# A change to a kernel

A Trainium2 kernel in raw Bass for eight cores. Each change is traced through the code before it is run; then its result is given, and at the end why.

## The inputs

From the reference program:

~~~python
kernel_name = 'mk_sandwich_d1_jaxref_2048_5f0d7f'
def setup_inputs(seed: int = 0):
    np.random.seed(seed)
    _w = jnp.asarray
    def _L0_attn_setup():
        import jax, jax.numpy as jnp
        import numpy as np
        import math
        D = 256
        N = 2048
        B = 8
        N_PLUS_1 = 2048
        key = jax.random.key(seed)
        k1, k2, k3, k4, k5 = jax.random.split(key, 5)
        scale = 1.0 / math.sqrt(D)
        return {'Z_in': jax.random.normal(k1, (B, D + 1, N), dtype=jnp.float32), 'A_l': jax.random.normal(k2, (D, D), dtype=jnp.float32) * scale, 'r_l': jax.random.normal(k3, (1,), dtype=jnp.float32), 'B_l': jax.random.normal(k4, (D, D), dtype=jnp.float32) * scale, 'C_l': jax.random.normal(k5, (D, D), dtype=jnp.float32) * scale}
    _L0_attn_in = _L0_attn_setup()
    def _L0_ffn_setup():
        import jax, jax.numpy as jnp
        import numpy as np
        HIDDEN = 2048
        INTER = 5632
        B, S = (2, 2048)
        def _ternary(key, shape):
            return jax.random.randint(key, shape, -1, 2).astype(jnp.float32)
        key = jax.random.key(seed)
        ks = jax.random.split(key, 7)
        x = jax.random.normal(ks[0], (B, S, HIDDEN), dtype=jnp.float32)
        gate_w = _ternary(ks[1], (INTER, HIDDEN))
        up_w = _ternary(ks[2], (INTER, HIDDEN))
        down_w = _ternary(ks[3], (HIDDEN, INTER))
        gate_s = jax.random.uniform(ks[4], (INTER,), minval=0.01, maxval=0.1, dtype=jnp.float32)
        up_s = jax.random.uniform(ks[5], (INTER,), minval=0.01, maxval=0.1, dtype=jnp.float32)
        down_s = jax.random.uniform(ks[6], (HIDDEN,), minval=0.01, maxval=0.1, dtype=jnp.float32)
        return {'x': x, 'gate_w': gate_w, 'up_w': up_w, 'down_w': down_w, 'gate_s': gate_s, 'up_s': up_s, 'down_s': down_s}
    _L0_ffn_in = _L0_ffn_setup()
    _d = {
        "L0_attn_Z_in": _L0_attn_in["Z_in"],
        "L0_attn_A_l": _L0_attn_in["A_l"],
        "L0_attn_r_l": _L0_attn_in["r_l"],
        "L0_attn_B_l": _L0_attn_in["B_l"],
        "L0_attn_C_l": _L0_attn_in["C_l"],
        "L0_ffn_gate_w": _L0_ffn_in["gate_w"],
        "L0_ffn_up_w": _L0_ffn_in["up_w"],
        "L0_ffn_down_w": _L0_ffn_in["down_w"],
        "L0_ffn_gate_s": _L0_ffn_in["gate_s"],
        "L0_ffn_up_s": _L0_ffn_in["up_s"],
        "L0_ffn_down_s": _L0_ffn_in["down_s"],
    }
    _x0 = _d["L0_attn_Z_in"]
    _d["L0_attn_Z_in"] = jax.random.normal(jax.random.fold_in(jax.random.key(seed), 1), (4, 2048, 2048), dtype=_x0.dtype)
    del _x0
    return _d
~~~

## The kernel

This version passes the check below. Parts that the changes do not touch are left out, as marked.

~~~python
from contextlib import ExitStack
import numpy as np
import ml_dtypes
import concourse.bass as bass
import concourse.mybir as mybir
from concourse.bass_utils import run_bass_kernel_spmd
F32 = mybir.dt.float32
BF16 = mybir.dt.bfloat16
AF = mybir.ActivationFunctionType
ALU = mybir.AluOpType
AX = mybir.AxisListType
P = 128
D = 2048
R = 1024
DT = R // P
NT = D // P
MQ = 512
NQ = D // MQ
J = 256
# ... lines 20 to 23 left out
ORD = [2, 3, 0, 1, 4, 5, 6, 7]
# ... lines 25 to 33 left out
B11, B21, B12, B22, T1, T2, T4 = range(7)
T3 = B12
PROD = {1: (A11, B11), 2: (A12, B21), 3: (S4, B22), 4: (A22, T4),
# ... lines 37 to 39 left out
def build_nc():
# ... lines 41 to 43 left out
    t_xtop = nc.dram_tensor("xtop", [J, D], F32, kind="ExternalInput")
    t_bc = nc.dram_tensor("bc", [P, 3, 2, J], F32, kind="ExternalInput")
    t_cpk = nc.dram_tensor("cpk", [P, C_N], F32, kind="ExternalInput")
    t_idm = nc.dram_tensor("idm", [P, 2, P], BF16, kind="ExternalInput")
# ... lines 48 to 54 left out
    def sb(name, shape, dtype=F32, stack=glob):
        return stack.enter_context(nc.sbuf_tensor(name, shape, dtype))
    cpk = sb("cpks", [P, C_N])
    idm = sb("idms", [P, 2, P], BF16)
# ... lines 59 to 71 left out
    sS = sb("sS", [P, DT])
# ... lines 73 to 102 left out
    ((vp, lc, pc), (stg,), (hdn, tmp)) = views(
        28672,
        [("vp", [P, 2, D], F32), ("lc", [P, 2, D], BF16),
         ("pc", [P, D], BF16)],
        [("stg", [P, 3, 2, J], F32)],
        [("hdn", [P, HS, R], BF16), ("tmp", [P, 4, MQ], F32)])
    ((_, bcb, amixb, gT, Xn, V, _, att),
     (bop, _, acch, stage, dT),
     (x1r, junk, _, accl), (_, dwm)) = views(
        122880,
        [("padA", [P, 32768 // 4], F32),
         ("bcb", [P, 2, 2, J], BF16), ("amixb", [P, 2, J], BF16),
         ("gT", [P, 2, J], BF16),
         ("Xn", [P, 2, D], BF16), ("V", [P, 2, D], BF16),
         ("padD", [P, 4096 // 4], F32), ("att", [P, NT, D], BF16)],
        [("bop", [P, 7, 8, MQ], BF16), ("padH", [P, 4, R], F32),
# ... lines 119 to 121 left out
         ("padE", [P, 20480 // 4], F32), ("accl", [P, 2, 4, R], F32)],
        [("padG", [P, 110592 // 4], F32), ("dwm", [P, 2, 2, 2, MQ], BF16)])
    ((_, xT, xr), (wr, ws, sg, dwr, dS), (_, dwl), (_, dsB)) = views(
        70656,
        [("padB", [P, 24576 // 4], F32), ("xT", [P, 3, NT, P], BF16),
         ("xr", [P, 4, D], F32)],
        [("wr", [P, WS, 4, R], BF16), ("ws", [P, 2, 2, R], BF16),
         ("sg", [P, 4, MQ], BF16), ("dwr", [P, 2, 6, 2, MQ], BF16),
         ("dS", [P, 3, 3, MQ], BF16)],
        [("padF", [P, 36864 // 4], F32), ("dwl", [P, 6, 2, 2, MQ], BF16)],
        [("padC", [P, 16384 // 4], F32), ("dsB", [P, D], F32)])
# ... lines 133 to 141 stand in the diff
    d_bc, d_idm, d_cpk, d_amx = sem("d_bc"), sem("d_idm"), sem("d_cpk"), sem("d_amx")
    d_xl = [sem(f"d_xl{s}") for s in range(4)]
    d_sp = [sem(f"d_sp{i}") for i in range(DT)]
    d_w = [[sem(f"d_w{s}") for s in range(WS)]] * 2
    d_dw = [sem(f"d_dw{j}") for j in range(2)]
    d_dl = [sem(f"d_dl{j}") for j in range(2)]
    d_c, d_cl = sem("d_c"), sem("d_cl")
# ... lines 149 to 162 stand in the diff
    v_p, v_sc, v_vw, v_bw, v_st6, v_st7 = (sem(n) for n in (
        "v_p", "v_sc", "v_vw", "v_bw", "v_st6", "v_st7"))
# ... lines 165 to 172 stand in the diff
    def att_by(n):
        on_a = sum(p in ATT_A[q] for q in range(4) for p in range(8)
                   if 8 * q + p <= n)
        if n % 8 in ATT_A[n // 8]:
            return a_att, on_a
        return v_att, n + 1 - on_a + (n == 31)
    def pair_bank(n):
        q, p = n // 8, n % 8
        return (4, 6, 0)[n % 3 if q < 2 else (p + 1) % 2]
    MIX = [(0, 0), (0, 1), (0, 2), (1, 0), (1, 1), (0, 3), (1, 2), (1, 3)]
    MIX += [(i, q) for i in range(2, DT) for q in range(NQ)]
    MIX_N = {t: k + 1 for k, t in enumerate(MIX)}
# ... lines 185 to 234 left out
    STEPS = ((A11, B11), (A12, B21), (S2, T2), (S1, T1), (S3, T3), (S4, B22),
# ... lines 236 to 248 left out
    def sync(e):
        def load_x(i):
            dt = ORD[i]
# ... lines 252 to 254 left out
        def store_x1(i):
            dt = ORD[i]
            e.wait_ge(v_x1, i + 1)
            e.dma_start(t_y.ap()[dt * P:(dt + 1) * P, :],
                        xr[:, i % 4, :]).then_inc(d_sp[i], 16)
        for k, (lo, hi) in enumerate([(0, R), (R, D)]):
            for jt in range(2):
                e.dma_start(xr[:, 2 + jt, lo:hi],
                            t_xtop.ap()[jt * P:(jt + 1) * P, lo:hi]).then_inc(
                                d_xt[jt][k], 16)
        e.wait_ge(d_xt[0][1], 16)
        load_x(0)
        e.dma_start(idm[:, :, :], t_idm.ap()).then_inc(d_idm, 16)
# ... lines 268 to 282 stand in the diff
        e.wait_ge(p_p, pn(NM - 1, 3))
        e.wait_ge(d_sp[6], 16)
        e.dma_start(x1r[:, 0, :], t_y.ap()[6 * P:7 * P, :]).then_inc(d_xo6, 16)
        e.wait_ge(d_c, 16 * UNITS)
        e.dma_start(accl[:, 0, :, :],
                    t_c21.ap().rearrange("t p c -> p t c")).then_inc(d_cl, 16)
        e.wait_ge(d_sp[7], 16)
        e.dma_start(x1r[:, 1, :], t_y.ap()[7 * P:8 * P, :]).then_inc(d_xo7, 16)
        for k in range(2):
            e.wait_ge(v_st6, k + 1)
# ... lines 293 to 302 left out
    def gpsimd(e):
# ... lines 304 to 331 left out
        e.wait_ge(a_lnf, 6)
        load_dw(0, 0, 0)
        load_dw(0, 0, 1)
        for m in range(2, NM):
# ... lines 336 to 338 left out
            if b:
                if n < 2:
                    if u == 0:
                        e.wait_ge(d_sp[6], 16)
                        e.wait_ge(a_lnf, 7)
# ... lines 344 to 374 left out
        for tt in range(6):
            e.wait_ge(a_nrm, tt + 1)
            e.wait_ge(d_sp[ORD.index(tt)], 16)
            e.dma_start(halves(t_y.ap()[tt * P:(tt + 1) * P, :]), row(tt),
                        accum_op=ALU.add).then_inc(d_ya, 16)
    def tensor(e):
        def idle(n):
            for _ in range(n):
                e.matmul(ps[:, 3, :], att[:, NT - 1, 0:P],
                         att[:, NT - 1, 0:MQ], start=True, stop=True)
        def v_mm(q, banks):
            if q == 0:
                e.wait_ge(a_g, 2)
                e.wait_ge(v_xn, 1)
                e.wait_ge(a_xn, 1)
            elif q == 1:
                e.wait_ge(v_xn, 4)
                e.wait_ge(a_xn, 4)
# ... lines 393 to 401 stand in the diff
                        ps[:, banks[jt], :], gT[:, kt, jt * P:(jt + 1) * P],
                        Xn[:, kt, q * MQ:(q + 1) * MQ],
                        start=(kt == 0), stop=(kt == 1))
                t.then_inc(p_v, 1)
        def score_mm(q, nt):
            n = 8 * q + nt // 2
            bk = pair_bank(n) + nt % 2
            if nt == 0:
                e.wait_ge(a_v, q + 1)
                e.wait_ge(v_v, q + 1)
            if q == 0 and nt % 4 == 0:
                e.wait_ge(v_xn, nt // 4 + 1)
# ... lines 414 to 423 stand in the diff
                    ps[:, bk, :], Xn[:, jt, nt * P:(nt + 1) * P],
                    V[:, jt, q * MQ:(q + 1) * MQ],
                    start=(jt == 0), stop=(jt == 1))
            if nt % 2 == 1:
                t.then_inc(p_s, 1)
# ... lines 429 to 437 stand in the diff
                elif k == 3:
                    e.wait_ge(v_v, 4)
                else:
                    e.wait_ge(*att_by(14))
# ... lines 442 to 448 stand in the diff
                t.then_inc(p_m, 1)
        def t0(i, q):
            for nt in range(NT):
                t0_mm(i, q, nt)
# ... lines 453 to 483 stand in the diff
                for jt in range(2):
                    t = e.matmul(o, Xn[:, jt, nt * P:(nt + 1) * P],
# ... lines 486 to 507 stand in the diff
                    ps[:, bk, :],
                    wr[:, m, gi * 2 + ht // 8, (ht % 8) * P:(ht % 8 + 1) * P],
                    bop[:, (B11, B21, B12, B22)[2 * h + ht // 8], ht % 8, :],
                    start=(ht == 0), stop=(ht == HT - 1))
            t.then_inc(p_pl, 1)
        def product(m, k):
            a_bk, b_bk = banks_of(m)
            bk = {2: 5, 5: b_bk, 3: b_bk}.get(k, a_bk)
            wk, bs = PROD[k]
# ... lines 517 to 530 stand in the diff
                e.wait_ge(v_ws, wn(m, 2))
                e.wait_ge(a_c, cn(m, 1))
                if m == 2:
# ... lines 534 to 540 stand in the diff
                    e.wait_ge(a_s, sn(m, 0))
            elif k == 7:
                e.wait_ge(v_ws, wn(m, 3))
                e.wait_ge(a_c, cn(m, 6))
                if m == 2:
                    e.wait_ge(v_t3, 1)
            elif k == 4:
                e.wait_ge(a_c, cn(m, 7))
                if m == 2:
                    e.wait_ge(v_ts, 12)
# ... lines 551 to 553 left out
            for c in range(8):
                t = e.matmul(
                    ps[:, bk, :], w_at(m, wk)[:, c * P:(c + 1) * P],
                    bop[:, bs, c, :], start=(k in (1, 2, 5) and c == 0),
                    stop=(c == 7), skip_group_check=(k not in (1, 2)))
            t.then_inc(p_p, 1)
        def down_step(u, k):
            b, j, tp = u // 4, u % 4 // 2, u % 2
            first = j == 0 and tp == 0
            if k == 0:
# ... lines 564 to 569 left out
                else:
                    e.wait_ge(a_s, 5)
# ... lines 572 to 587 left out
            for z in range(2):
                lo = (2 * tp + z) * P
                for p in range(3):
# ... lines 591 to 595 left out
                    else:
                        lhs = dS[:, (S1, S2, S4).index(ka), p, :]
                    if kb in (B11, B12):
                        rhs = dwr[:, j, 2 * p, kb // B12, :]
                    elif kb in (B21, B22):
                        rhs = dwr[:, j, 2 * p + 1, kb // B22, :]
                    else:
                        rhs = dT[:, (T1, T2, T4).index(kb), p, :]
                    at = lo + (MQ if ka in (A21, A22) else 0)
                    t = e.matmul(
                        ps[:, 2 * (k % 2) + z, :], lhs[:, at:at + P], rhs,
# ... lines 607 to 609 left out
        def down_mm(tt, gi, hc, bk):
            return e.matmul(
                ps[:, bk, :], hdn[:, gi % HS, tt * P:(tt + 1) * P],
                dw_row(gi, hc),
                start=(gi == BASE[LB]), stop=(gi == IT - 1))
        def down_needs(gi, tt):
            e.wait_ge(v_h, hn(gi, tt // 4))
            if tt == 0 and gi == BASE[LB]:
                e.wait_ge(d_dl[0], 96)
            if tt == 0 and gi == IT - 2:
                e.wait_ge(d_dl[1], 32)
        e.wait_ge(v_idle, 1)
        e.wait_ge(d_xt[0][0], 16)
        idle(17)
# ... lines 624 to 630 stand in the diff
        idle(8)
        v_mm(0, (0, 1))
        for nt in range(NT):
            score_mm(0, nt)
            if nt == 11:
                v_mm(1, (2, 3))
        for nt in range(NT):
            score_mm(1, nt)
            if nt == 11:
                v_mm(2, (2, 3))
        def spread(i, q, lo, nt):
            if nt < lo:
                return
            at = -(-(nt - lo) * NT // (NT - lo))
            to = -(-(nt + 1 - lo) * NT // (NT - lo))
            for k in range(at, to):
                t0_mm(i, q, k)
        for nt in range(NT):
# ... lines 649 to 657 stand in the diff
            score_mm(3, nt)
# ... lines 659 to 667 stand in the diff
        t0(1, 2)
        t0(1, 3)
# ... lines 670 to 706 stand in the diff
        plain(0, 1, 1, 1)
        e.wait_ge(a_s, 2)
        plain(1, 0, 1, 2)
        e.wait_ge(v_h, 2)
        plain(1, 1, 1, 3)
        for m in range(2, NM):
            u = unit(m)
            for k, (mm, kk) in enumerate(((m, 6), (m, 5), (m, 7), (m + 1, 1),
                                          (m, 4), (m + 1, 2), (m, 3))):
                if mm < NM and (m < NM - 1 or kk > 4):
# ... lines 717 to 732 left out
        for tt in range(1, DT):
            for hc in range(4):
                bk = 4 * (tt % 2) + hc
# ... lines 736 to 743 left out
                for gi in range(BASE[LB], IT):
                    if tt == 4 and hc == 0:
                        down_needs(gi, tt)
                    t = down_mm(tt, gi, hc, bk)
                t.then_inc(p_d, 1)
    def vector(e):
# ... lines 750 to 755 left out
        def chunk(i, c):
            if c == 0:
                e.wait_ge(d_xl[i % 4], 16 * (i // 4 + 1))
                if i > 0:
                    e.wait_ge(v_nmu, i)
            e.bn_stats(bn6[:, c, :],
                       xr[:, i % 4, c * MQ:(c + 1) * MQ]).then_inc(v_st, 1)
        def ends(i):
            dt = ORD[i]
            e.wait_ge(v_st, 4 * i + 4)
            mine(e.bn_aggr(mv1[:, dt, :],
                           bn6[:, :, :].rearrange("p a b -> p (a b)")))
            settle()
            e.tensor_scalar_mul(nmu1[:, dt:dt + 1], mv1[:, dt, 0:1],
                                -1.0).then_inc(v_nmu, 1)
            mine(e.tensor_scalar(e1[:, dt:dt + 1], mv1[:, dt, 1:2], EPS, EPS,
                                 ALU.add, ALU.mult))
            rl = cpk[:, C_RL:C_RL + 1]
            if dt < 2:
                if i == 2:
                    e.wait_ge(d_cpk, 16)
                e.wait_ge(a_sd, i - 1)
                mine(e.tensor_tensor(
                    sS[:, dt:dt + 1], sd1[:, dt:dt + 1],
                    cpk[:, C_OM + dt:C_OM + dt + 1], ALU.mult))
                settle()
                e.scalar_tensor_tensor(
                    sS[:, dt:dt + 1], cpk[:, C_MK + dt:C_MK + dt + 1], rl,
                    sS[:, dt:dt + 1], ALU.mult, ALU.add).then_inc(v_ss, 1)
            else:
                if i == 0:
                    e.wait_ge(d_cpk, 16)
                e.tensor_tensor(
                    sS[:, dt:dt + 1], cpk[:, C_MK + dt:C_MK + dt + 1], rl,
                    ALU.mult).then_inc(v_ss, 1)
        def v_out(q, banks):
            e.wait_ge(p_v, 2 * q + 2)
            e.tensor_copy(V[:, 1, q * MQ:(q + 1) * MQ],
                          ps[:, banks[1], :]).then_inc(v_v, 1)
        def att_out(n):
            q, p = n // 8, n % 8
            if p in ATT_A[q]:
                return
            bk = pair_bank(n)
            e.wait_ge(p_s, n + 1)
            e.tensor_scalar_max(
                att[:, 2 * p:2 * p + 2, q * MQ:(q + 1) * MQ],
                ps[:, bk:bk + 2, :], 0.0).then_inc(v_att, 1)
            if n == 31:
                e.wait_ge(v_att, att_by(n)[1] - 1)
                e.tensor_scalar(att[:, NT - 1, D - 1:D], att[:, NT - 1, D - 1:D],
# ... lines 807 to 817 stand in the diff
        def epi(i, q):
            dt, k = ORD[i], MIX_N[(i, q)]
            qs = slice(q * MQ, (q + 1) * MQ)
            e.wait_ge(p_m, k)
            if q == 0:
                e.wait_ge(v_ss, i + 1)
                if i == 0:
                    e.wait_ge(a_amx, 1)
# ... lines 826 to 832 stand in the diff
            dt = ORD[i]
            c = slice(dt, dt + 1)
            e.wait_ge(v_epi, MIX_N[(i, 3)])
            mine(e.reduce_sum(m1s[:, c], nacc[:, dt, :], AX.X))
            settle()
            mine(e.scalar_tensor_tensor(
                va[:, c], m1s[:, c], -1.0 / (D * D), m1s[:, c],
                ALU.mult, ALU.mult))
        def norm_a_var(i):
            dt = ORD[i]
            c = slice(dt, dt + 1)
            e.wait_ge(a_sq1, SQ1_N[(i, 1)])
            mine(e.reduce_sum(q1s[:, c], sq1[:, dt, :], AX.X))
            settle()
            e.scalar_tensor_tensor(
                va[:, c], q1s[:, c], 1.0 / D, va[:, c],
                ALU.mult, ALU.add).then_inc(v_va, 1)
        def x1(i):
            dt = ORD[i]
            c = slice(dt, dt + 1)
            e.wait_ge(a_rn, i + 1)
            e.scalar_tensor_tensor(
                xr[:, i % 4, :], vp[:, i % 2, :], rN[:, c], xr[:, i % 4, :],
                ALU.mult, ALU.add, accum_out=s2a[:, c]).then_inc(v_x1, 1)
        def norm_b(i):
            dt = ORD[i]
            c = slice(dt, dt + 1)
            e.wait_ge(v_x1, i + 1)
            mine(e.scalar_tensor_tensor(
                vb[:, c], s2a[:, c], -1.0 / (D * D), s2a[:, c],
                ALU.mult, ALU.mult))
            mine(e.scalar_tensor_tensor(
                cN[:, c], m1s[:, c], -1.0 / D, rN[:, c], ALU.mult, ALU.mult))
            e.wait_ge(v_own, own[0] - 1)
            e.wait_ge(a_sq2, i + 1)
            e.scalar_tensor_tensor(
                vb[:, c], q2a[:, c], 1.0 / D, vb[:, c],
                ALU.mult, ALU.add).then_inc(v_vb, 1)
            e.wait_ge(a_r2, i + 1)
# ... lines 872 to 889 stand in the diff
                    e.wait_ge(v_ts, 3 * (i - 4) + k)
                e.tensor_tensor(
                    bop[:, out, :, o:o + P], bop[:, in0, :, o:o + P],
                    bop[:, in1, :, o:o + P], ALU.subtract).then_inc(v_ts, 1)
        def gated(gi, h, q, src):
            if gi < HS:
                e.wait_ge(v_x1, min(7 + gi // 4, 8))
            else:
                e.wait_ge(p_d, 28 * (blk_of(gi - HS) + 1))
            e.wait_ge(a_s, sn(gi, h))
            e.scalar_tensor_tensor(
                hdn[:, gi % HS, h * MQ:(h + 1) * MQ], src,
# ... lines 902 to 919 left out
        def join(m, k):
            a_bk, b_bk = banks_of(m)
            slot = (cn(m, {2: 1, 7: 7, 3: 6}[k]) - 1) % 4
            bk = 5 if k == 2 else b_bk
            e.wait_ge(p_p, pn(m, 5 if k == 7 else k))
            e.wait_ge(a_c, cn(m, {2: 1, 7: 7, 3: 6}[k]))
            e.tensor_tensor(tmp[:, slot, :], tmp[:, slot, :], ps[:, bk, :],
# ... lines 927 to 948 left out
        def hd_sums(b, p):
# ... lines 950 to 952 left out
            if p == 0:
                if b == 0:
                    e.wait_ge(d_sp[7], 16)
                    e.wait_ge(a_lnf, 8)
# ... lines 957 to 969 left out
        def down_out(u, k):
# ... lines 971 to 975 left out
            src = ps[:, 2 * (k % 2):2 * (k % 2) + 2, :]
            e.wait_ge(p_d, 7 * u + k + 1)
            if b == 0 and k in (0, 2, 3):
                e.tensor_copy(dst, src).then_inc(v_a, 1)
            else:
# ... lines 981 to 984 left out
                e.tensor_tensor(dst, dst, src, ALU.add).then_inc(v_a, 1)
        e.memset(eps_c[:, :], EPS).then_inc(v_eps, 1)
        e.memset(att[:, NT - 1, 0:MQ], 0.0).then_inc(v_idle, 1)
# ... lines 988 to 1002 left out
        for q in range(NQ):
            qs = slice(q * MQ, (q + 1) * MQ)
            e.tensor_scalar(Xn[:, 0, qs], xr[:, 2, qs], mvx[:, 0, 0:1],
# ... lines 1006 to 1008 left out
        for p in range(8):
            att_out(p)
            if p == 1:
                chunk(0, 0)
            elif p == 3:
                chunk(0, 1)
            elif p == 5:
                v_out(1, (2, 3))
            elif p == 6:
                chunk(0, 2)
        for p in range(8):
            att_out(8 + p)
            if p == 0:
                chunk(0, 3)
            elif p == 1:
                ends(0)
            elif p == 5:
                v_out(2, (2, 3))
                chunk(1, 0)
# ... lines 1028 to 1034 stand in the diff
            elif p == 2:
                chunk(1, 3)
            elif p == 3:
                ends(1)
            elif p == 4:
                v_out(3, (2, 3))
            elif p == 5:
                chunk(2, 0)
            elif p == 6:
                chunk(2, 1)
        for p in range(8):
            att_out(24 + p)
# ... lines 1047 to 1053 stand in the diff
            elif p == 3:
                chunk(2, 3)
                ends(2)
            elif p == 4:
                chunk(3, 0)
            elif p == 5:
                chunk(3, 1)
            elif p == 6:
                chunk(3, 2)
            else:
                chunk(3, 3)
                ends(3)
        xt_out(2)
        epi(0, 2)
        epi(1, 0)
        epi(1, 1)
        epi(0, 3)
        norm_a_sum(0)
        norm_a_var(0)
        x1(0)
        epi(1, 2)
        norm_b(0)
# ... lines 1076 to 1113 stand in the diff
            w_sum(2, k)
        for gi in range(2):
            e.wait_ge(p_pl, 7 + gi)
            gated(gi, 1, 2 + gi, ps[:, 2 + gi, :])
        e.tensor_tensor(bop[:, T3, :, :], bop[:, B22, :, :], bop[:, B12, :, :],
                        ALU.subtract).then_inc(v_t3, 1)
        for m in range(2, NM):
            b, u = blk_of(m), unit(m)
            n = m - BASE[b]
            more = m + 1 < NM
            if n == 0:
# ... lines 1125 to 1142 left out
            if more:
                if m % 2:
                    e.wait_ge(p_p, pn(m, 4))
                    gated(2 * (m // 2) + 1, 0, 2, ps[:, banks_of(m)[0], :])
# ... lines 1147 to 1162 left out
        gated(IT - 1, 0, 2, ps[:, banks_of(NM - 1)[0], :])
        join(NM - 1, 3)
        def part(tt, k):
# ... lines 1166 to 1170 left out
            e.tensor_tensor(at, at, ps[:, 4 * (tt % 2) + k, :],
# ... lines 1172 to 1206 left out
        e.tensor_tensor(first, first, ps[:, 0:4, :], ALU.add).then_inc(v_a, 1)
# ... lines 1208 to 1244 left out
    def scalar(e):
# ... lines 1246 to 1251 left out
        def v_out(q, banks):
            e.wait_ge(p_v, 2 * q + 1)
            e.copy(V[:, 0, q * MQ:(q + 1) * MQ],
                   ps[:, banks[0], :]).then_inc(a_v, 1)
        def att_out(n):
            q, p = n // 8, n % 8
            if p not in ATT_A[q]:
                return
            bk = pair_bank(n)
            e.wait_ge(p_s, n + 1)
            e.activation(att[:, 2 * p:2 * p + 2, q * MQ:(q + 1) * MQ],
                         ps[:, bk:bk + 2, :], AF.Relu).then_inc(a_att, 1)
        def cast(i, half):
            dt = ORD[i]
# ... lines 1266 to 1273 stand in the diff
            c = slice(ORD[i], ORD[i] + 1)
            e.wait_ge(v_nmu, i + 1)
            mine(e.activation(lnt1[:, c], mv1[:, ORD[i], 1:2], AF.Ln,
                              bias=eps_c[:, :]))
            settle()
# ... lines 1279 to 1289 stand in the diff
            dt = ORD[i]
# ... lines 1291 to 1297 stand in the diff
        def norm_a(i):
            c = slice(ORD[i], ORD[i] + 1)
            e.wait_ge(v_va, i + 1)
            mine(e.activation(lnA[:, c], va[:, c], AF.Ln, bias=e1[:, c]))
            settle()
            e.activation(rN[:, c], lnA[:, c], AF.Exp,
                         scale=-0.5).then_inc(a_rn, 1)
        def square2(i):
            c = slice(ORD[i], ORD[i] + 1)
            e.wait_ge(v_x1, i + 1)
            e.wait_ge(a_sq1, SQ1_N[(i, 1)])
            e.activation(lc[:, i % 2, :], xr[:, i % 4, :], AF.Square,
                         accum_out=q2a[:, c]).then_inc(a_sq2, 1)
        def norm_b(i):
            c = slice(ORD[i], ORD[i] + 1)
            e.wait_ge(v_vb, i + 1)
            mine(e.activation(lnB[:, c], vb[:, c], AF.Ln, bias=eps_c[:, :]))
            settle()
            e.activation(r2[:, c], lnB[:, c], AF.Exp,
                         scale=-0.5).then_inc(a_r2, 1)
# ... lines 1318 to 1330 stand in the diff
                    e.wait_ge(v_h, 1 + gi)
            elif gi < 4:
                if q >= 2:
                    e.wait_ge(v_h, q + 1)
            else:
                e.wait_ge(v_h, hn(gi - 2, h))
            e.activation(sg[:, q, :], src, AF.Silu,
                         scale=cpk[:, C_GS + gi:C_GS + gi + 1]).then_inc(a_s, 1)
        def take(m, k):
            c = cn(m, k) - 1
            bk = banks_of(m)[0]
            e.wait_ge(p_p, pn(m, k))
            if c >= 4:
                m0, k0 = 2 + (c - 4) // 3, (2, 3, 7)[(c - 4) % 3]
                li, h = LI_H[k0]
                gi = 2 * (m0 // 2) + li
                e.wait_ge(*((v_h, hn(gi, h)) if m0 % 2 else (a_s, sn(gi, h))))
            e.copy(tmp[:, c % 4, :], ps[:, bk, :]).then_inc(a_c, 1)
        def joined(m, k):
            if m % 2 == 0:
                li, h = LI_H[k]
                slot = (cn(m, {2: 1, 7: 7, 3: 6}[k]) - 1) % 4
                e.wait_ge(v_j, jn(m, k))
                silu(2 * (m // 2) + li, h, 2 * li + h, tmp[:, slot, :])
        e.wait_ge(v_eps, 1)
# ... lines 1356 to 1362 stand in the diff
        e.activation(rx[:, :], lnx[:, :], AF.Exp, scale=-0.5).then_inc(a_rx, 1)
        e.wait_ge(a_rx, 1)
        e.wait_ge(v_nb, 1)
        for q in range(NQ):
            qs = slice(q * MQ, (q + 1) * MQ)
            e.activation(Xn[:, 1, qs], xr[:, 3, qs], AF.Identity,
                         scale=rx[:, 1:2], bias=nbx[:, :]).then_inc(a_xn, 1)
        v_out(0, (0, 1))
        for p in range(8):
            att_out(p)
            if p == 5:
                v_out(1, (2, 3))
        for p in range(8):
            att_out(8 + p)
            if p == 2:
                cast(0, 0)
            elif p == 4:
                cast(0, 1)
            elif p == 5:
                v_out(2, (2, 3))
            elif p == 6:
                e.wait_ge(d_amx, 16)
# ... lines 1385 to 1402 stand in the diff
                square1(0, 0)
            elif p == 5:
                cast(2, 1)
            elif p == 7:
                sd(3)
        xt_out(2)
        cast(3, 0)
        cast(3, 1)
        square1(1, 0)
        square1(0, 1)
        norm_a(0)
        square2(0)
        norm_b(0)
# ... lines 1416 to 1440 stand in the diff
            e.wait_ge(p_pl, 5 + gi)
            silu(gi, 1, 2 + gi, ps[:, gi, :])
        for m in range(2, NM):
            u = unit(m)
            take(m, 6)
            take(m, 7)
            joined(m, 7)
            if m + 1 < NM:
                take(m + 1, 1)
                if m % 2 == 0:
                    e.wait_ge(p_p, pn(m, 4))
                    silu(2 * (m // 2) + 1, 0, 2, ps[:, banks_of(m)[0], :])
                joined(m + 1, 2)
                joined(m, 3)
            if u is not None:
# ... lines 1456 to 1458 left out
                e.copy(stage[:, :, :], ps[:, 0:2, :]).then_inc(a_st, 1)
# ... lines 1460 to 1506 left out
def kernel(L0_attn_Z_in, L0_attn_A_l, L0_attn_r_l, L0_attn_B_l, L0_attn_C_l,
# ... lines 1508 to 1524 left out
    def two(m):
        return m.reshape(2, P, J).transpose(1, 0, 2)
# ... lines 1527 to 1536 left out
    for c in range(8):
        b, h = c // 2, c % 2
        xr = np.ascontiguousarray(Z[b, h * R:(h + 1) * R, :])
        xtop = np.ascontiguousarray(Z[b, :J, :])
        amix = A_l.T if h == 0 else np.zeros((J, J), f32)
# ... lines 1542 to 1553 left out
        idm = np.stack([eye, eye * (0.0 if h == 0 else 1.0)], axis=1)
        in_maps.append({
            "x": xr, "xtop": xtop, "bc": bc, "cpk": cpk,
            "idm": np.ascontiguousarray(idm).astype(ml_dtypes.bfloat16),
# ... lines 1558 to 1565 left out
~~~

## The check

Each version is built for the chip and then run in the instruction-level simulator with its race detector on. The run must end, and the outputs must be finite and agree with the reference within bounds. A version can fail by a data race, a semaphore race, a deadlock, NaN or inf, wrong values, a read of memory that it has not written, or a refusal by the build. The simulator fills memory that was never written with NaN and refuses most reads of bytes that still belong to an earlier tile. The race detector takes semaphore waits and drains, with what follows from them, as order. Queue order serves between TensorE's matmuls and transposes, except in the row-tile case below; on another engine it does not order a compute instruction's write after an earlier compute instruction's read, whatever the distance. It also counts as data races, when nothing orders them, two engines on one PSUM bank and 32-partition quadrant, reads included; two matmuls from different row tiles of one tiling mode into one bank and quadrant; and two Pool instructions in which different Q7 cores both read or both write the same 16 partitions, the cores being counted from each operand's start partition. A wait on an engine's compute instruction covers its earlier compute instructions. Most reads of SBUF or PSUM bytes last written under another tensor's name are refused, padding included.

## Change 1, to the kernel above

~~~diff
--- before.py
+++ after.py
@@ -133,9 +133,14 @@
     acc22 = accl[:, 1, :, :]
     psum = ExitStack()
     ps = psum.enter_context(nc.psum_tensor("ps", [P, 8, MQ], F32))
-    def bank16(b):
-        return ps[:, b, :].bitcast(BF16)
-    T0B, TRB, LNB = (0, 1, 2, 3), (4, 5), (6, 7)
+    GB = (6, 7)
+    def t0_bank(k):
+        return k % 8 if k >= 16 else k % 4
+    XT_D = (0, 1, 4, 5, 6, 7)
+    def xt_dma(i):
+        return 16 * (XT_D.index(i) + 1)
+    def lt_by(i):
+        return d_lt[i % 2], 16 * (i // 2 + 1)
     def sem(name):
         return es.enter_context(nc.semaphore(name))
     d_xt = [[sem(f"d_xt{jt}{k}") for k in range(2)] for jt in range(2)]
@@ -149,14 +154,16 @@
     d_ds, d_xo6, d_xo7 = sem("d_ds"), sem("d_xo6"), sem("d_xo7")
     d_ya = sem("d_ya")
     d_y = [sem(f"d_y{k}") for k in range(4)]
-    p_g, p_v, p_s, p_xt, p_m, p_l = (sem(n) for n in (
-        "p_g", "p_v", "p_s", "p_xt", "p_m", "p_l"))
+    d_xtr = sem("d_xtr")
+    d_lt = [sem(f"d_lt{k}") for k in range(2)]
+    p_g, p_v, p_s, p_xt, p_m = (sem(n) for n in (
+        "p_g", "p_v", "p_s", "p_xt", "p_m"))
     p_pl, p_p, p_d = sem("p_pl"), sem("p_p"), sem("p_d")
     v_eps, v_idle, v_own, v_mv, v_nb, v_xn, v_v, v_att = (sem(n) for n in (
         "v_eps", "v_idle", "v_own", "v_mv", "v_nb", "v_xn", "v_v", "v_att"))
-    v_xt, v_st, v_nmu, v_ss, v_epi, v_va, v_x1, v_vb, v_ng, v_l = (
+    v_xt, v_st, v_nmu, v_ss, v_epi, v_va, v_x1, v_vb, v_ng = (
         sem(n) for n in ("v_xt", "v_st", "v_nmu", "v_ss", "v_epi", "v_va",
-                         "v_x1", "v_vb", "v_ng", "v_l"))
+                         "v_x1", "v_vb", "v_ng"))
     v_ts, v_t3, v_ws, v_j, v_h, v_a = (sem(n) for n in (
         "v_ts", "v_t3", "v_ws", "v_j", "v_h", "v_a"))
     v_w4, v_dt, v_ds = sem("v_w4"), sem("v_dt"), sem("v_ds")
@@ -165,8 +172,8 @@
     a_g, a_own, a_rx, a_xn, a_v, a_att, a_xt, a_amx, a_cast, a_sd = (
         sem(n) for n in ("a_g", "a_own", "a_rx", "a_xn", "a_v", "a_att",
                          "a_xt", "a_amx", "a_cast", "a_sd"))
-    a_sq1, a_rn, a_sq2, a_r2, a_lnf, a_l, a_s, a_c = (sem(n) for n in (
-        "a_sq1", "a_rn", "a_sq2", "a_r2", "a_lnf", "a_l", "a_s", "a_c"))
+    a_sq1, a_rn, a_sq2, a_r2, a_lnf, a_s, a_c = (sem(n) for n in (
+        "a_sq1", "a_rn", "a_sq2", "a_r2", "a_lnf", "a_s", "a_c"))
     a_sqw, a_rw, a_nrm = sem("a_sqw"), sem("a_rw"), sem("a_nrm")
     a_st = sem("a_st")
     ATT_A = [(0, 2, 3, 5, 7), (0, 2, 4, 6), (0, 2, 4, 6), (0, 2, 4, 6)]
@@ -268,15 +275,34 @@
         e.dma_start(cpk[:, :], t_cpk.ap()).then_inc(d_cpk, 16)
         load_x(1)
         e.dma_start(stg[:, 2, :, :], t_bc.ap()[:, 2]).then_inc(d_amx, 16)
+        def turn_x(i):
+            e.wait_ge(a_cast, 2 * i + 2)
+            e.dma_start_transpose(xT[:, i % 3, :, :], pc[:, :]).then_inc(
+                d_xtr, 16)
+        def turn_l(i):
+            dt = ORD[i]
+            o = (dt % 4) * P
+            b = (B11, B12)[dt // 4]
+            e.wait_ge(a_lnf, i + 1)
+            if i >= 2:
+                e.wait_ge(*lt_by(i - 2))
+            e.dma_start_transpose(
+                bop[:, b:b + 2, :, o:o + P].rearrange("p a k c -> p (a k) c"),
+                lc[:, i % 2, :]).then_inc(d_lt[i % 2], 16)
         e.wait_ge(v_xn, 4)
         load_x(2)
         e.wait_ge(a_xn, 4)
         load_x(3)
+        turn_x(0)
+        turn_x(1)
         for p in range(DT):
+            if 4 <= p + 2 < DT:
+                e.wait_ge(p_m, MIX_N[(p - 1, 3)])
+                turn_x(p + 2)
             store_x1(p)
+            turn_l(p)
             if p < 4:
                 e.wait_ge(d_sp[p], 16)
-                e.wait_ge(a_lnf, p + 1)
                 load_x(p + 4)
         e.wait_ge(p_p, pn(NM - 3, 3))
         e.dma_start(dsB[:, :], t_ds.ap()).then_inc(d_ds, 16)
@@ -393,9 +419,6 @@
             else:
                 e.wait_ge(a_v, q)
                 e.wait_ge(v_v, q)
-                if q == 3:
-                    e.wait_ge(a_xt, 1)
-                    e.wait_ge(v_xt, 1)
             for jt in range(2):
                 for kt in range(2):
                     t = e.matmul(
@@ -414,10 +437,7 @@
                 e.wait_ge(a_xn, nt // 4 + 1)
             if nt % 2 == 0:
                 before = [k for k in range(n) if pair_bank(k) == pair_bank(n)]
-                if n == 27:
-                    e.wait_ge(a_xt, 2)
-                    e.wait_ge(v_xt, 2)
-                elif before:
+                if before:
                     e.wait_ge(*att_by(before[-1]))
             for jt in range(2):
                 t = e.matmul(
@@ -429,9 +449,14 @@
         def t0_mm(i, q, nt):
             k = MIX_N[(i, q)] - 1
             if nt == 0:
-                e.wait_ge(a_xt, i + 1)
-                e.wait_ge(v_xt, i + 1)
-                if k >= 4:
+                if i in XT_D:
+                    e.wait_ge(d_xtr, xt_dma(i))
+                else:
+                    e.wait_ge(a_xt, i - 1)
+                    e.wait_ge(v_xt, i - 1)
+                if k >= 20:
+                    e.wait_ge(v_epi, k - 7)
+                elif k >= 4:
                     e.wait_ge(v_epi, k - 3)
                 elif k == 2:
                     e.wait_ge(a_v, 4)
@@ -442,7 +467,7 @@
             if i == 0 and nt % 2 == 0:
                 e.wait_ge(*att_by(8 * q + nt // 2))
             t = e.matmul(
-                ps[:, T0B[k % 4], :], xT[:, i % 3, nt, :],
+                ps[:, t0_bank(k), :], xT[:, i % 3, nt, :],
                 att[:, nt, q * MQ:(q + 1) * MQ],
                 start=(nt == 0), stop=(nt == NT - 1))
             if nt == NT - 1:
@@ -453,31 +478,16 @@
         def xt_tr(i, g):
             dt = ORD[i]
             e.wait_ge(a_cast, 2 * i + g + 1)
-            if i == 0:
+            if i == 2:
                 e.wait_ge(d_idm, 16)
-                e.wait_ge(*((a_v, 3) if g == 0 else (v_v, 3)))
-            elif i == 1:
-                e.wait_ge(*att_by(25))
-            elif i == 2:
                 e.wait_ge(*att_by(31 - g))
                 e.wait_ge(a_amx, 1)
-            elif i == 3:
-                if g == 0:
-                    e.wait_ge(a_xt, 3)
-                else:
-                    e.wait_ge(a_l, 1)
-                    e.wait_ge(v_l, 1)
-            elif g == 0 or i == 4:
-                e.wait_ge(a_xt, i)
+            elif g == 0:
+                e.wait_ge(a_xt, 1)
             else:
-                e.wait_ge(v_xt, i)
+                e.wait_ge(v_xt, 1)
             for k in range(8):
                 nt = g * 8 + k
-                if dt >= 2:
-                    bk = ((2, 3) if i == 0 else TRB)[g]
-                    t = e.transpose(bank16(bk)[:, k * P:(k + 1) * P],
-                                    pc[:, nt * P:(nt + 1) * P], idm[:, 0, :])
-                    continue
                 o = ps[:, 4 + 2 * g + k // 4, (k % 4) * P:(k % 4 + 1) * P]
                 e.matmul(o, pc[:, nt * P:(nt + 1) * P], idm[:, 1, :],
                          start=True, stop=False)
@@ -486,22 +496,6 @@
                                  amixb[:, jt, dt * P:(dt + 1) * P],
                                  start=False, stop=(jt == 1))
             t.then_inc(p_xt, 1)
-        def ltr(i):
-            for g in range(2):
-                if g == 0:
-                    e.wait_ge(a_lnf, i + 1)
-                if i == 0:
-                    e.wait_ge(v_xt, 3)
-                elif i == 1:
-                    e.wait_ge(v_xt, 4)
-                else:
-                    e.wait_ge(*((a_l, i) if g == 0 else (v_l, i)))
-                for k in range(8):
-                    ht = g * 8 + k
-                    t = e.transpose(
-                        bank16(LNB[g])[:, k * P:(k + 1) * P],
-                        lc[:, i % 2, ht * P:(ht + 1) * P], idm[:, 0, :])
-                t.then_inc(p_l, 1)
         def plain(m, gi, h, bk):
             for ht in range(HT):
                 t = e.matmul(
@@ -517,14 +511,14 @@
             if k == 1:
                 e.wait_ge(d_w[0][m % WS], 16 * (m // WS + 1))
                 if m == 2:
-                    e.wait_ge(a_xt, 8)
+                    e.wait_ge(v_epi, 29)
                 elif m == 3:
-                    e.wait_ge(v_l, 8)
+                    e.wait_ge(v_epi, 32)
                 else:
                     e.wait_ge(v_j, jn(m - 2, 3))
             elif k == 2:
                 if m == 2:
-                    e.wait_ge(v_xt, 8)
+                    e.wait_ge(v_epi, 30)
                 else:
                     e.wait_ge(v_j, jn(m - 1, 2))
             elif k == 6:
@@ -534,7 +528,7 @@
                     e.wait_ge(v_ts, 11)
             elif k == 5:
                 if m == 2:
-                    e.wait_ge(a_l, 8)
+                    e.wait_ge(v_epi, 31)
                 elif (m - 1) % 2:
                     e.wait_ge(v_h, hn(m - 1, 0))
                 else:
@@ -624,7 +618,7 @@
         e.wait_ge(d_bc, 16)
         for kt in range(2):
             for it in range(2):
-                t = e.matmul(ps[:, LNB[kt], 0:J],
+                t = e.matmul(ps[:, GB[kt], 0:J],
                              bcb[:, 1, it, kt * P:(kt + 1) * P],
                              bcb[:, 0, it, :], start=(it == 0), stop=(it == 1))
             t.then_inc(p_g, 1)
@@ -649,9 +643,6 @@
             score_mm(2, nt)
             spread(0, 0, 4, nt)
             spread(0, 1, 6, nt)
-            if nt == 1:
-                xt_tr(0, 0)
-                xt_tr(0, 1)
             if nt == 9:
                 v_mm(3, (2, 3))
         for nt in range(NT):
@@ -659,9 +650,6 @@
             spread(0, 2, 0, nt)
             spread(1, 0, 4, nt)
             spread(1, 1, 8, nt)
-            if nt == 3:
-                xt_tr(1, 0)
-                xt_tr(1, 1)
         xt_tr(2, 0)
         xt_tr(2, 1)
         t0(0, 3)
@@ -670,37 +658,29 @@
         for i in range(2, DT):
             t0(i, 0)
             t0(i, 1)
-            ltr(i - 2)
+            if i == 2:
+                xt_tr(3, 0)
+                xt_tr(3, 1)
             t0(i, 2)
-            done = 0
-            if i + 1 < DT:
-                xt_tr(i + 1, 0)
-                done = 4
-                for nt in range(done):
-                    t0_mm(i, 3, nt)
-                xt_tr(i + 1, 1)
-            for nt in range(done, NT):
-                t0_mm(i, 3, nt)
+            t0(i, 3)
         e.wait_ge(d_w[0][0], 16)
         e.wait_ge(d_w[1][0], 16)
-        e.wait_ge(a_l, 4)
-        e.wait_ge(v_l, 4)
-        e.wait_ge(v_epi, 29)
+        e.wait_ge(*lt_by(2))
+        e.wait_ge(*lt_by(3))
+        e.wait_ge(v_epi, 25)
         plain(0, 0, 0, 0)
         e.wait_ge(d_w[0][1], 16)
         e.wait_ge(d_w[1][1], 16)
-        e.wait_ge(v_epi, 30)
+        e.wait_ge(v_epi, 26)
         plain(1, 0, 0, 1)
-        ltr(6)
-        e.wait_ge(v_epi, 31)
+        e.wait_ge(v_epi, 27)
         plain(0, 1, 0, 2)
-        e.wait_ge(v_epi, 32)
+        e.wait_ge(v_epi, 28)
         plain(1, 1, 0, 3)
-        ltr(7)
         product(2, 1)
         product(2, 2)
-        e.wait_ge(a_l, 8)
-        e.wait_ge(v_l, 8)
+        e.wait_ge(*lt_by(6))
+        e.wait_ge(*lt_by(7))
         e.wait_ge(a_s, 1)
         plain(0, 0, 1, 0)
         e.wait_ge(v_h, 1)
@@ -807,11 +787,8 @@
                                 cpk[:, C_LM:C_LM + 1], None,
                                 ALU.mult).then_inc(v_att, 1)
         def xt_out(i):
-            e.wait_ge(p_xt, 2 * i + 2)
-            if ORD[i] >= 2:
-                src = bank16(3 if i == 0 else TRB[1])
-            else:
-                src = ps[:, 6:8, :].rearrange("p b c -> p (b c)")
+            e.wait_ge(p_xt, 2 * i - 2)
+            src = ps[:, 6:8, :].rearrange("p b c -> p (b c)")
             e.tensor_copy(xT[:, i % 3, 8:16, :],
                           src.rearrange("p (k c) -> p k c", c=P)).then_inc(
                               v_xt, 1)
@@ -826,7 +803,7 @@
                 if i > 1:
                     e.wait_ge(v_x1, i - 1)
             e.scalar_tensor_tensor(
-                vp[:, i % 2, qs], ps[:, T0B[(k - 1) % 4], :], sS[:, dt:dt + 1],
+                vp[:, i % 2, qs], ps[:, t0_bank(k - 1), :], sS[:, dt:dt + 1],
                 xr[:, i % 4, qs], ALU.mult, ALU.add,
                 accum_out=nacc[:, dt, q:q + 1]).then_inc(v_epi, 1)
         def norm_a_sum(i):
@@ -872,18 +849,9 @@
             e.scalar_tensor_tensor(
                 ng2[:, c], s2a[:, c], -1.0 / D, r2[:, c],
                 ALU.mult, ALU.mult).then_inc(v_ng, 1)
-        def lnt_out(i):
-            dt = ORD[i]
-            o = (dt % 4) * P
-            e.wait_ge(p_l, 2 * i + 2)
-            e.tensor_copy(
-                bop[:, (B21, B22)[dt // 4], :, o:o + P],
-                bank16(LNB[1]).rearrange("p (k c) -> p k c", c=P)).then_inc(
-                    v_l, 1)
         def t_sums(i):
             o = (ORD[i] % 4) * P
-            e.wait_ge(a_l, i + 1)
-            e.wait_ge(v_l, i + 1)
+            e.wait_ge(*lt_by(i))
             for k, (out, in0, in1) in enumerate(
                     ((T1, B12, B11), (T2, B22, T1), (T4, B21, T2))):
                 if k:
@@ -1028,7 +996,6 @@
         for p in range(8):
             att_out(16 + p)
             if p == 0:
-                xt_out(0)
                 chunk(1, 1)
             elif p == 1:
                 chunk(1, 2)
@@ -1047,7 +1014,6 @@
             if p == 0:
                 epi(0, 0)
             elif p == 1:
-                xt_out(1)
                 chunk(2, 2)
             elif p == 2:
                 epi(0, 1)
@@ -1076,38 +1042,35 @@
         epi(1, 3)
         for i in range(2, DT):
             p = i - 1
-            ahead = 2 < i < DT - 1
+            ahead = i + 2 < DT
             norm_a_sum(p)
-            if ahead:
-                chunk(i + 1, 0)
-                chunk(i + 1, 1)
             norm_a_var(p)
-            if ahead:
-                chunk(i + 1, 2)
             x1(p)
-            if ahead:
-                chunk(i + 1, 3)
-                ends(i + 1)
             epi(i, 0)
+            if ahead and i > 2:
+                chunk(i + 2, 0)
             epi(i, 1)
-            lnt_out(i - 2)
-            if 4 <= i - 2 < 6:
+            if i == 2:
+                xt_out(3)
+            if 4 <= i - 2:
                 t_sums(i - 2)
-            if i + 1 < DT:
-                xt_out(i + 1)
+            if ahead and i > 2:
+                chunk(i + 2, 1)
             norm_b(p)
             epi(i, 2)
+            if ahead:
+                for c in range(2 if i > 2 else 0, 4):
+                    chunk(i + 2, c)
+                ends(i + 2)
             epi(i, 3)
         norm_a_sum(LAST)
         norm_a_var(LAST)
         x1(LAST)
-        lnt_out(6)
+        t_sums(6)
         norm_b(LAST)
-        t_sums(6)
         for gi in range(2):
             e.wait_ge(p_pl, 2 + 2 * gi)
             gated(gi, 0, 2 + gi, ps[:, 1 + 2 * gi, :])
-        lnt_out(7)
         t_sums(7)
         join(2, 2)
         for k in range(3):
@@ -1266,8 +1229,10 @@
             hs = slice(half * R, (half + 1) * R)
             if half == 0:
                 e.wait_ge(v_nmu, i + 1)
-                if i:
-                    e.wait_ge(p_xt, 2 * i)
+                if i - 1 in XT_D:
+                    e.wait_ge(d_xtr, xt_dma(i - 1))
+                elif i:
+                    e.wait_ge(p_xt, 2 * i - 4)
             e.activation(pc[:, hs], xr[:, i % 4, hs], AF.Identity,
                          bias=nmu1[:, dt:dt + 1]).then_inc(a_cast, 1)
         def sd(i):
@@ -1279,11 +1244,8 @@
             e.activation(sd1[:, c], lnt1[:, c], AF.Exp,
                          scale=0.5).then_inc(a_sd, 1)
         def xt_out(i):
-            e.wait_ge(p_xt, 2 * i + 1)
-            if ORD[i] >= 2:
-                src = bank16(2 if i == 0 else TRB[0])
-            else:
-                src = ps[:, 4:6, :].rearrange("p b c -> p (b c)")
+            e.wait_ge(p_xt, 2 * i - 3)
+            src = ps[:, 4:6, :].rearrange("p b c -> p (b c)")
             e.copy(xT[:, i % 3, 0:8, :],
                    src.rearrange("p (k c) -> p k c", c=P)).then_inc(a_xt, 1)
         def square1(i, half):
@@ -1291,7 +1253,7 @@
             hs = slice(half * R, (half + 1) * R)
             e.wait_ge(v_epi, MIX_N[(i, 2 * half + 1)])
             if i >= 2:
-                e.wait_ge(p_l, 2 * i - 2)
+                e.wait_ge(*lt_by(i - 2))
             e.activation(lc[:, i % 2, hs], vp[:, i % 2, hs], AF.Square,
                          accum_out=sq1[:, dt, half:half + 1]).then_inc(
                              a_sq1, 1)
@@ -1318,13 +1280,6 @@
             e.wait_ge(v_ng, i + 1)
             e.activation(lc[:, i % 2, :], xr[:, i % 4, :], AF.Identity,
                          scale=r2[:, c], bias=ng2[:, c]).then_inc(a_lnf, 1)
-        def lnt_out(i):
-            dt = ORD[i]
-            o = (dt % 4) * P
-            e.wait_ge(p_l, 2 * i + 1)
-            e.copy(bop[:, (B11, B12)[dt // 4], :, o:o + P],
-                   bank16(LNB[0]).rearrange("p (k c) -> p k c", c=P)).then_inc(
-                       a_l, 1)
         def silu(gi, h, q, src):
             if gi < 2:
                 if h:
@@ -1356,7 +1311,7 @@
         mine(e.activation(warm[:, :], eps_c[:, :], AF.Ln, bias=eps_c[:, :]))
         for kt in range(2):
             e.wait_ge(p_g, kt + 1)
-            e.copy(gT[:, kt, :], ps[:, LNB[kt], 0:J]).then_inc(a_g, 1)
+            e.copy(gT[:, kt, :], ps[:, GB[kt], 0:J]).then_inc(a_g, 1)
         e.wait_ge(v_mv, 2)
         mine(e.activation(lnx[:, :], mvx[:, :, 1], AF.Ln, bias=eps_c[:, :]))
         settle()
@@ -1385,18 +1340,14 @@
                 e.copy(amixb[:, :, :], stg[:, 2, :, :]).then_inc(a_amx, 1)
         for p in range(8):
             att_out(16 + p)
-            if p == 0:
-                xt_out(0)
-            elif p == 3:
+            if p == 3:
                 cast(1, 0)
             elif p == 4:
                 cast(1, 1)
                 v_out(3, (2, 3))
         for p in range(8):
             att_out(24 + p)
-            if p == 1:
-                xt_out(1)
-            elif p == 3:
+            if p == 3:
                 sd(2)
             elif p == 4:
                 cast(2, 0)
@@ -1416,25 +1367,22 @@
         square1(1, 1)
         for i in range(2, DT):
             p = i - 1
-            norm_a(p)
-            square2(p)
-            lnt_out(i - 2)
             if 2 < i < DT - 1:
                 cast(i + 1, 0)
                 cast(i + 1, 1)
-            if i + 1 < DT:
-                xt_out(i + 1)
+            norm_a(p)
+            square2(p)
+            if i == 2:
+                xt_out(3)
             norm_b(p)
             square1(i, 0)
             square1(i, 1)
         norm_a(LAST)
         square2(LAST)
-        lnt_out(6)
         norm_b(LAST)
         for gi in range(2):
             e.wait_ge(p_pl, 1 + 2 * gi)
             silu(gi, 0, 2 + gi, ps[:, 2 * gi, :])
-        lnt_out(7)
         take(2, 1)
         joined(2, 2)
         for gi in range(2):
~~~

### Trace

1. The diff, hunk by hunk.
- Setup: `bank16`, `T0B`, `TRB`, `LNB` go. `GB`, `t0_bank`, `XT_D`, `xt_dma` and `lt_by` come in. Semaphores `p_l`, `a_l`, `v_l` go; `d_xtr` and `d_lt[2]` come in.
- Sync: `turn_x` (DMA transpose `pc` to `xT`) and `turn_l` (DMA transpose `lc` to `bop`).
- TensorE: two waits lost in `v_mm` and `score_mm`; `t0_mm` waits and banks; `xt_tr` only for i = 2, 3; `ltr` removed; `product` and `plain` waits replaced.
- Vector: `xt_out` counts, `epi` banks, `lnt_out` removed, `t_sums` waits `lt_by`, `chunk`/`ends` moved.
- Scalar: `cast` and `square1` waits, `xt_out` counts, `lnt_out` removed, the loop reordered, `take(2, 1)` now directly after the silu pair.

2. Operands of the transposes. Both are 2-byte, SBUF to SBUF, 128 partitions, issued from SP only, so there is one transposing stream; the Trainium skill's DMA page requires HWDGE and forbids concurrent streams. `bop[:, b:b+2, :, o:o+P]` has steps 4096 and 512 elements; 8*512 = 4096, so `(a k)` merges. B11, B21, B12, B22 are 0 to 3, so b = 0 gives B11/B21 and b = 2 gives B12/B22, as the old copies did. Legal by what is printed.

3. Do increments of `d_xtr` mix? `XT_D` gives 16, 32, 48, 64, 80, 96 for i = 0, 1, 4, 5, 6, 7. `turn_x(1)` waits `a_cast` 4, and `cast(1, 0)` waits `d_xtr` 16. `turn_x(4)` waits `a_cast` 10, and earlier `cast(2, 0)` waited 32. `cast(7, 0)` waits 80. Each transpose is issued after the previous one landed. For `d_lt`, `turn_l(i)` itself waits `lt_by(i - 2)`. No semaphore race.

4. Reuse of `xT[:, i % 3]`. `turn_x(4)` writes slot 1 after `p_m` MIX_N[(1,3)]; `turn_x(5)` slot 2 after (2,3); `turn_x(6)` slot 0 after (3,3); `turn_x(7)` slot 1 after (4,3). `xt_out(3)` writes slot 0 after `p_xt` 4, behind t0(0,3) on TensorE, whose matmuls complete in order. Closed.

5. Can the Sync order deadlock? At p = 2, `turn_x(4)` stands before `store_x1(2)` and needs `cast(4)`, Scalar's first work at i = 3. That needs `ends(4)`, which Vector does at i = 2, needing `load_x(4)` from p = 0, which needs `a_lnf` 1 and `d_sp[0]`. Scalar's `norm_b(0)` precedes the loop. At p = 4, `turn_x(6)` needs `cast(6)` at Scalar i = 5, whose wait is `d_xtr` 64, from `turn_x(5)` at p = 3, which sits behind `turn_l(2)` (`a_lnf` 3, Scalar i = 3). `chunk(6, 0)` at Vector i = 4 needs `load_x(6)`, behind `turn_l(2)`. No cycle.

6. PSUM. k = 16 uses bank 0 after `v_epi` 13 (k = 12, bank 0). k = 20 uses bank 4, last read by `xt_out(3)`; t0(3,0) waited `a_xt` 2 and `v_xt` 2. k = 24 uses bank 0 after `v_epi` 17, the epilogue of k = 16. k = 28 to 31 use banks 4 to 7. The plains wait `v_epi` 25 to 28 for banks 0 to 3, and the first products wait 29 to 32. `xt_tr(2)` uses 4 to 7 after `att_by(31 - g)`. Closed.

7. `t_sums(4)` reads columns of dt = 4 and dt = 0; dt = 0 is i = 2, the same parity, and `d_lt[0] >= 48` covers it. i = 5 pairs with i = 3 likewise. `plain(.., 0, ..)` waits `lt_by(2)` and `lt_by(3)`, which cover i = 0 to 3. `square1(i, 0)` waits `lt_by(i - 2)` before overwriting `lc[:, i % 2]`. Closed.

8. The removed `lnt_out` and `ltr` waits also guarded the overlays of `lc`. The first `views` group is `vp` 2*2048*4 = 16384, `lc` 8192, `pc` 4096, against `hdn` [P, HS, R] and `tmp` [P, 4, MQ] F32 = 8192. Is the leading number a size? Third group: 32768 + 2048 + 1024 + 1024 + 8192 + 8192 + 4096 + 65536 = 122880, its number exactly. Second group's wr list: ws 8192 + sg 4096 + dwr 24576 + dS 9216 = 46080, and 70656 - 46080 = 24576 = three `wr` slots of 8192. First list: 16384 + 8192 + 4096 = 28672. So they read as sizes.

9. With 28672 as the size, `hdn` has at most 20480 bytes. If the list fills the region as the others do, HS = 10, and `tmp` takes bytes 20480 to 28672. `lc[:, 0]` is 16384 to 20480, `lc[:, 1]` 20480 to 24576, `pc` 24576 to 28672. So `tmp` slots 0 and 1 are `lc[:, 1]`, and slots 2 and 3 are `pc`. The line that sets HS is left out; `min(7 + gi // 4, 8)` fits 2048 bytes per gi from the region's start.

10. Who reads `lc[:, 1]` last? `turn_l(7)`, a DMA reading `lc[:, 7 % 2, :]`, finishing at `lt_by(7)` = `d_lt[1]` >= 64. Who writes `tmp` slot 0 first? Scalar's `take(2, 1)`: c = `cn(2, 1) - 1`, the first copy, so 0, and `e.copy(tmp[:, 0, :], ...)`. Does anything order the two? `take` waits only `p_p` at `pn(2, 1)`; c < 4 skips the other waits.

11. Following `p_p` back: TensorE runs `plain(1, 1, 0, 3)`, `product(2, 1)`, `product(2, 2)`, and only then `e.wait_ge(*lt_by(6))` and `e.wait_ge(*lt_by(7))`. `product(2, 1)` waits `d_w[0][2]` and `v_epi` 29. Earlier TensorE waits reach `lt_by(2)`, `lt_by(3)` and `v_epi` 32. `v_epi` 32 is Vector's `epi(7, 3)`, before the final `lc` is even produced. On Scalar, the items before `take(2, 1)` are `norm_b(LAST)`, which writes `lc[:, 1]` and raises `a_lnf` to 8, then `silu(0, 0)` and `silu(1, 0)`, gated on `p_pl` 1 and 3. Scalar's last `d_lt[1]` wait is `square1(7, 0)` with `lt_by(5)`. None reaches `d_lt[1]` 64.

12. Does Vector help? `t_sums(7)` waits `lt_by(7)`, but it precedes `join(2, 2)`, which comes after the copy. In the old code Scalar's own `lnt_out(7)` waited `p_l` 15, and `ltr(7)` stood before `product(2, 1)` on TensorE, so the old `lc` reads came first. That order was deleted with them. Thus the ACT write of `tmp` slot 0 and the DMA read of `lc[:, 1]` are unordered.

13. Remaining overlays. `tmp` slots 2 and 3 over `pc`: `turn_x(7)` landed before t0(7,*), which precede the products. `hdn` gi 8 and 9 over `lc[:, 0]`: their products come after `lt_by(6)`. `T1`, `T2`, `T4` lie over `bcb` to `padD`, clear of `att`. All closed.

14. Weighing: operand legality, semaphores, queues and banks hold. One fault stands: `take(2, 1)` overwrites the bytes that `turn_l(7)` still may read, with no wait on `d_lt[1]` 64 in between. If the DMA happens to finish first the values are right, but the detector works on order, not time. HS rests on the sum in step 9, and left-out weight loads could in principle carry an order, though `wr` does not overlay `lc`. The forecast is a data race.

Verdict before the run: it fails with a data race (chance of passing: 12 in 100).

### Result

The version failed with a data race.

~~~text
RaceCondition: Single-core race (core 0)
WRITE(tmp) without proper synchronization with prior op READ(lc) that updates d_lt1 to 64, but this WRITE only waited on d_lt1 >= 48. The prior op is SDMA packets on HWDGE queue of SP (qSPDynamicHW) engines 0,1,2,3,4,5,6,7,8,9,10,11,12,13,14,15 (#36 on engine 0).
Prior Instruction I-121 :  SP DmaTransposeAnt out=[dt.bfloat16@bop_set+8576:[[28672, 128], [512, 16], [1, 128]]] in=[dt.bfloat16@lc_set+2048:[[4096, 128], [1, 2048]]] tile_src_rows=16 tile_src_cols=128  update:S[d_lt1]+=16
Current Instruction I-664 : ACT TensorCopy out=[dt.float32@tmp_set:[[2048, 128], [1, 512]]] in=[dt.float32@ps_set+2048:[[4096, 128], [1, 512]]]  update:S[a_c]++1
~~~

## Trying a fix

Steps 10 to 12 found it: I-664 is `take(2, 1)` writing `tmp` slot 0, I-121 is `turn_l(7)` reading `lc[:, 1]`. The 48 is `lt_by(5)` in `square1(7, 0)`, the missing 64 `lt_by(7)`. One Scalar wait before the first `tmp` write covers both overlaid slots.

~~~diff
--- before.py
+++ after.py
@@ -1384,4 +1384,5 @@
             e.wait_ge(p_pl, 1 + 2 * gi)
             silu(gi, 0, 2 + gi, ps[:, 2 * gi, :])
+        e.wait_ge(*lt_by(7))
         take(2, 1)
         joined(2, 2)
~~~

The wait puts all writes of `tmp` slots 0 and 1 behind the transpose's read; Vector's in-place joins follow `a_c`. No cycle arises: `turn_l(7)` needs `a_lnf` 8, raised by `norm_b(LAST)` earlier on Scalar, `v_x1` 8 and `lt_by(5)`. Slots 2 and 3 lie over `pc`, whose last read TensorE awaited in `t0(7, 0)`. The counts of `d_lt` are unchanged. A second race resting on left-out loads or waits remains the main risk, and it is small. Chance of passing: 84 in 100.

The patched version passed the check.

The run confirms that the one added wait cures the fault and that the check finds no second one behind it; the patched version was not run on a chip. The direct transposes and the shortened TensorE queue stay. Given up is only the freedom of Scalar's `take(2, 1)`, and of what follows it on that queue, to start before `turn_l(7)` has landed. TensorE could instead have waited for `lt_by(7)` before `product(2, 1)`, since `take(2, 1)` waits for that product (not run). That slot 1 lies over `lc[:, 1]` and slots 2 and 3 over `pc` still rests on step 9's layout, as the line that sets HS is left out.

## Why change 1 failed

A count of its semaphore shows a transfer done only when it is the full completion count; the rule is from the DMA page of the Trainium skill. The count of an earlier transfer on the same semaphore says nothing of the last one's read.

In the passing kernel TensorE read `lc` in `ltr(7)` before `product(2, 1)`, and Scalar's `lnt_out(7)` waited on `p_l` 15. The change removed both.

A chip is exposed too: the copy could overwrite `lc` while the DMA still reads it, and `bop` would hold wrong data (not run).

The trace in hindsight. The forecast was right. Steps 10 to 12 decided it. Step 11 is false in "Earlier TensorE waits reach `lt_by(2)`, `lt_by(3)` and `v_epi` 32": before `product(2, 1)` the waits reach 28, and that product waits for 29; 32 belongs to m == 3. It is also one call early in "Scalar's last `d_lt[1]` wait is `square1(7, 0)`": `square1(7, 1)` comes later and waits for the same 48, so the conclusion holds. Step 4 is false in "`xt_out(3)` writes slot 0 after `p_xt` 4" for the Scalar half, which waits for 2 * 3 - 3 = 3; the conclusion holds. Step 8 swaps two labels: of the printed `views` groups, 122880 is the second and 70656 the third; its sums are right. Steps 8 and 9 inferred the layout, with HS left out, and step 10 guessed `cn(2, 1)` as 1. The message's pair, `tmp_set` with no offset against `lc_set+2048`, settles the overlap and slot 0.

To carry over. When an engine's reads of a buffer are replaced by a DMA read, check that every later writer of its bytes, tensors overlaid on it included, is ordered after that read, for example by a wait for the DMA's full count, be it the writer's own wait or one that another engine passes on. The order that the old reads carried is gone.
